# A change to a kernel

A Trainium2 kernel in raw Bass. Each change is traced through the code before it is run; then its result is given, and at the end why.

## The inputs

From the reference program:

~~~python
kernel_name = 'mk_adj_ffn_d2_adj_r2_067f51'
~~~

The reference program's inputs, by name, type and shape:

~~~text
x: float32 [2048, 256]
adj: float32 [2048, 2048]
L0_gnn_W_sa: float32 [256, 256]
L0_gnn_a_sa: float32 [1, 512]
L0_gnn_W_gcnb: float32 [256, 256]
L0_gnn_b_gcnb: float32 [256]
L0_gnn_Wa: float32 [1, 512]
L0_gnn_ba: float32 [1]
L0_gnn_Wb: float32 [1, 512]
L0_gnn_bb: float32 [1]
L0_ffn_gate_w: float32 [256, 8]
L0_ffn_gate_b: float32 [8]
L0_ffn_w1: float32 [8, 256, 1024]
L0_ffn_b1: float32 [8, 1024]
L0_ffn_w2: float32 [8, 1024, 256]
L0_ffn_b2: float32 [8, 256]
L1_gnn_W: float32 [4, 64, 64]
L1_gnn_V: float32 [4, 2, 64, 1]
L1_gnn_enc_bn_gamma: float32 [256]
L1_gnn_enc_bn_beta: float32 [256]
L1_gnn_enc_mlp_W: float32 [256, 256]
L1_gnn_enc_mlp_b: float32 [256]
L1_gnn_enc_mlp_bn_gamma: float32 [256]
L1_gnn_enc_mlp_bn_beta: float32 [256]
L1_gnn_dec_mlp_W: float32 [256, 256]
L1_gnn_dec_mlp_b: float32 [256]
L1_gnn_dec_mlp_bn_gamma: float32 [256]
L1_gnn_dec_mlp_bn_beta: float32 [256]
L1_ffn_Wg: float32 [256, 8]
L1_ffn_bg: float32 [8]
L1_ffn_W1: float32 [8, 256, 1024]
L1_ffn_b1: float32 [8, 1024]
L1_ffn_W2: float32 [8, 1024, 256]
L1_ffn_b2: float32 [8, 256]
~~~

## The kernel

This version passes the check below. Parts that the changes do not touch are left out, as marked.

~~~python
from contextlib import ExitStack
import concourse.bass as bass
from concourse import mybir
F32 = mybir.dt.float32
BF16 = mybir.dt.bfloat16
F32R = mybir.dt.float32r
I32 = mybir.dt.int32
U32 = mybir.dt.uint32
ALU = mybir.AluOpType
ACT = mybir.ActivationFunctionType
AX_X = mybir.AxisListType.X
P = 128
N = 2048
NT = N // P
D = 256
KC = D // P
E = 8
F = 1024
FT = F // P
TOP = 2
BLK = 256
BT = BLK // P
NB = (TOP * N + E * (BLK - 1)) // BLK
ST = NB * BT
# ... lines 25 to 28 left out
ds = bass.ds
# ... lines 30 to 33 left out
class Shared:
    pass
class Chain:
    def __init__(self, eng, sem):
        self.eng, self.sem, self.count = eng, sem, 0
    def did(self, ins):
        ins.then_inc(self.sem, 1)
        self.count += 1
    def settle(self):
        self.eng.wait_ge(self.sem, self.count)
    def link(self, ins):
        self.did(ins)
        self.settle()
# ... lines 47 to 51 left out
def layer_norm_vector(k, dve, chain, var_ready, std_ready, tile_ready, x_ready=None):
# ... lines 53 to 60 left out
    chain.settle()
    v.tensor_scalar(k.ln_var[:], k.ln_mv[:, :, 1], LN_EPS, None, ALU.add).then_inc(var_ready, 1)
    dve.wait_ge(std_ready, 1)
    chain.link(v.reciprocal(k.ln_rstd[:], k.ln_std[:]))
    rstd_of(chain, v, k.ln_rstd[:], k.ln_var[:], k.ln_tmp[:], None)
    for n in range(NT):
        v.tensor_scalar(k.xn[:, n, :], k.x[:, n, :], k.ln_mv[:, n, 0:1], k.ln_rstd[:, n:n + 1],
                        ALU.subtract, ALU.mult).then_inc(tile_ready, 1)
# ... lines 69 to 75 stand in the diff
            pe.wait_ge(pair_sb, q - 1)
        for c in range(KC):
            for t in range(2):
# ... lines 79 to 84 stand in the diff
        k.nc.scalar.activation(k.xnT[:, :, q * 2 * P:(q + 1) * 2 * P],
                               ps[:, q % 2, :].rearrange("p (c t) -> p c t", c=KC), ACT.Copy).then_inc(pair_sb, 1)
def phase_load(k, I):
    nc = k.nc
    RING = 4
    with ExitStack() as ctx:
        adj_rows = ctx.enter_context(nc.sbuf_tensor("adj_rows", [P, RING, N], F32))
        vec_rows = ctx.enter_context(nc.sbuf_tensor("vec_rows", [VEC_ROWS, P], F32))
# ... lines 93 to 99 left out
        ps_xn = ctx.enter_context(nc.psum_tensor("ps_xn_a", [P, 2, 512], F32))
# ... lines 101 to 105 left out
        vec_ps, vec_sb, b1_sb, b1_out = k.sem("vec_ps"), k.sem("vec_sb"), k.sem("b1_sb"), k.sem("b1_out")
        dve_done, var_ready, std_ready = k.sem("dve_done_a"), k.sem("var_a"), k.sem("std_a")
        tile_ready, pair_ps, pair_sb = k.sem("tile_a"), k.sem("pair_ps_a"), k.sem("pair_sb_a")
# ... lines 109 to 123 left out
        with nc.Block() as block:
            @block.sync
            def _(sp):
                for q in range(4):
                    sp.dma_start(k.x[:, 4 * q:4 * q + 4, :], xv[:, 4 * q:4 * q + 4, :]).then_inc(x_in[q], 16)
                def load(i, u, first):
                    if not first:
                        sp.wait_ge(adj_ps, (i - RING + 1) * GR)
                    sp.dma_start(adj_rows[:, u, :], I["adj"][ds(i * P, P), :]).then_inc(adj_in[u], 16)
# ... lines 133 to 137 left out
                sp.wait_ge(b1_sb, 2)
                sp.dma_start(k.b1_dram, b1_cols[:]).then_inc(b1_out, 16)
                sp.wait_ge(b1_out, 16)
            @block.gpsimd
            def _(pool):
# ... lines 143 to 150 left out
                g.iota(iota_i[:], pattern=[[1, P]], base=0, channel_multiplier=0).then_inc(consts, 1)
                g.iota(lane_i[:], pattern=[[1, 1]], base=1, channel_multiplier=1).then_inc(consts, 1)
                g.iota(tile_i[:], pattern=[[1, TOP * NT]], base=0, channel_multiplier=0).then_inc(consts, 1)
                g.iota(spare_i[:], pattern=[[P, ST]], base=TOP * N + 1, channel_multiplier=1).then_inc(consts, 1)
                pool.wait_ge(consts, 8)
                g.tensor_copy(k.iota[:], iota_i[:]).then_inc(consts, 1)
                g.tensor_copy(k.lane_id[:], lane_i[:]).then_inc(consts, 1)
                g.tensor_copy(k.tile_id[:].rearrange("p c n -> p (c n)"), tile_i[:]).then_inc(consts, 1)
                g.tensor_copy(k.spare[:], spare_i[:]).then_inc(consts, 1)
            @block.scalar
            def _(act):
# ... lines 162 to 164 left out
                act.dma_start(b1_rows[:, 0, :], I["L0_ffn_b1"].rearrange("e (m p) -> (e m) p", p=P)).then_inc(rows_in, 16)
                act.dma_start(b1_rows[:, 1, :], I["L1_ffn_b1"].rearrange("e (m p) -> (e m) p", p=P)).then_inc(rows_in, 16)
# ... lines 167 to 172 left out
                for l in range(2):
                    nc.scalar.activation(b1_cols[:, l, :], ps_vec[:, 128 + 64 * l:192 + 64 * l], ACT.Copy).then_inc(b1_sb, 1)
# ... lines 175 to 206 left out
            def _(dve):
                chain = Chain(dve, dve_done)
                layer_norm_vector(k, dve, chain, var_ready, std_ready, tile_ready, x_in)
                with dve.Fori(0, NT) as i:
                    for g in (1, 3):
                        dve.wait_ge(adj_ps, i * GR + g + 1)
                        nc.vector.tensor_copy(k.adjT[:, 4 * g:4 * g + 4, ds(i * P, P)],
                                              ps_adj[:, g, :].rearrange("p (j t) -> p j t", j=4)).then_inc(adj_sb_dve, 1)
# ... lines 215 to 219 left out
def phase_gnn0(k, I):
    nc = k.nc
    HALF = NT // 2
# ... lines 223 to 225 left out
    with ExitStack() as ctx:
        def sb(name, shape, dt=F32):
            return ctx.enter_context(nc.sbuf_tensor(name, shape, dt))
# ... lines 229 to 251 left out
        with ExitStack() as pctx, nc.Block() as block:
# ... lines 253 to 256 left out
            def _(dve):
# ... lines 258 to 275 left out
                for n in range(NT):
# ... lines 277 to 280 left out
                    v.tensor_tensor(conv_lo[:, n, :], ps_c[:, n % 2, 0:W], conv_hi[:, n, :].bitcast(F32), ALU.subtract).then_inc(proj_sb, 1)
# ... lines 282 to 302 left out
            def _(act):
                for n in range(NT):
                    act.wait_ge(proj_ps, n + 1)
                    nc.scalar.activation(hA[:, n, 0:D], ps_h[:, n % 2, 0:D], ACT.Copy).then_inc(proj_h, 1)
                for q in range(4):
                    act.wait_ge(left_ps, q + 1)
                    nc.scalar.activation(s_left[:, q * 512:(q + 1) * 512], ps_left[:, q, :], ACT.Copy).then_inc(left_sb, 1)
        with ExitStack() as pctx, nc.Block() as block:
            ps = pctx.enter_context(nc.psum_tensor("ps_half", [P, HALF, 512], F32))
# ... lines 312 to 336 left out
            AHEAD = RING - 1
            @block.scalar
            def _(act):
# ... lines 340 to 355 left out
                for half in range(2):
                    for j in range(NT):
# ... lines 358 to 362 left out
                        if NT - 1 - AHEAD <= j:
                            step = j - (NT - 1 - AHEAD)
# ... lines 365 to 378 left out
            def _(dve):
                v = nc.vector
                def leaky(half, j):
# ... lines 382 to 384 left out
                    v.scalar_tensor_tensor(out=ebuf[:, j % RING, :], in0=zbuf[:, j % 2, :], scalar=0.01,
                                           in1=zbuf[:, j % 2, :], op0=ALU.mult, op1=ALU.max).then_inc(leaky_ready, 1)
                def mask_edge(half, j):
                    dve.wait_ge(exp_ready, half * NT + j + 1)
                    v.tensor_tensor(ebuf[:, j % RING, :], ebuf[:, j % RING, :], k.adjT[:, j, half * HW_:(half + 1) * HW_],
                                    ALU.mult).then_inc(edge_ready, 1)
                def conv_out(half):
                    for i in range(HALF):
                        dve.wait_ge(conv_ps, half * HALF + i + 1)
                        v.tensor_tensor(b[:, i, :], ps[:, i, 0:D], k.b_gcnb[:], ALU.add)
                        v.tensor_tensor(gate[:, i, :], ps[:, i, D:W], small[:, half * HALF + i, 1:3], ALU.add).then_inc(conv_sb, 1)
# ... lines 396 to 398 left out
                def half_end(half):
                    dve.wait_ge(gate_ready, half + 1)
                    v.tensor_scalar(gate[:], gate[:], 0.5, 0.5, ALU.mult, ALU.add).then_inc(half_chain, 1)
                    dve.wait_ge(edge_used, (half + 1) * NT)
                    v.tensor_scalar(inv[:], ps[:, :, D:D + 1].rearrange("p i o -> p (i o)"), 1e-5, None, ALU.add).then_inc(half_chain, 1)
# ... lines 404 to 406 left out
                    v.tensor_tensor(inv[:], inv[:], gate[:, :, 0], ALU.mult).then_inc(half_chain, 1)
                    dve.wait_ge(half_chain, half * 4 + 4)
                    for i in range(HALF):
                        if half:
                            dve.wait_ge(x_done, (half - 1) * HALF + i + 1)
                        v.tensor_scalar(a[:, i, :], ps[:, i, 0:D], inv[:, i:i + 1], None, ALU.mult).then_inc(att_sb, 1)
                    for i in range(HALF):
                        dve.wait_ge(att_sb, HALF + half * HALF + i + 1)
                        v.scalar_tensor_tensor(out=a[:, i, :], in0=b[:, i, :], scalar=gate[:, i, 1:2], in1=a[:, i, :],
                                               op0=ALU.mult, op1=ALU.add).then_inc(mix_ready, 1)
                    for i in range(HALF):
                        dve.wait_ge(sig_ready, half * HALF + i + 1)
                        v.tensor_scalar(a[:, i, :], a[:, i, :], 0.5, 0.5, ALU.mult, ALU.add).then_inc(sum_ready, 1)
# ... lines 420 to 429 left out
            def _(pool):
                for n in range(NT):
                    pool.wait_ge(sum_ready, n + 1)
                    nc.gpsimd.tensor_tensor(k.x[:, n, :], k.x[:, n, :], a[:, n % HALF, :], ALU.add).then_inc(x_done, 1)
def block_norm(k, name):
    nc = k.nc
    with ExitStack() as ctx, nc.Block() as block:
        ps_xn = ctx.enter_context(nc.psum_tensor("ps_xn_" + name, [P, 2, 512], F32))
        dve_done, var_ready, std_ready = k.sem("dve_done_" + name), k.sem("var_" + name), k.sem("std_" + name)
        tile_ready, pair_ps, pair_sb = k.sem("tile_" + name), k.sem("pair_ps_" + name), k.sem("pair_sb_" + name)
        @block.vector
        def _(dve):
            layer_norm_vector(k, dve, Chain(dve, dve_done), var_ready, std_ready, tile_ready)
        @block.scalar
        def _(act):
            layer_norm_sqrt(k, act, var_ready, std_ready)
            transpose_xn_scalar(k, act, ps_xn, pair_ps, pair_sb)
# ... lines 447 to 453 stand in the diff
        def sb(nm, shape, dt=F32):
            return ctx.enter_context(nc.sbuf_tensor(f"{nm}_{name}", shape, dt))
        prob = sb("prob", [P, NT, E])
        stat = sb("stat", [P, NT])
        top = sb("top", [P, NT, E])
        top_i = sb("top_i", [P, NT, E], U32)
        pick = sb("pick", [P, NT, TOP])
        hot = sb("hot", [P, TOP, NT, E])
        both = sb("both", [P, NT, E])
        ahead = sb("ahead", [P, 2, NT, E])
        total = sb("total", [P, NT, E])
        blocks = sb("blocks", [P, E])
        ends = sb("ends", [P, 2, E])
# ... lines 467 to 474 stand in the diff
        holder, token_f, wrap = sb("holder", [P, ST]), sb("token_f", [P, ST]), sb("wrap", [P, ST])
        ps_i = ctx.enter_context(nc.psum_tensor("ps_i" + name, [P, 512], F32))
        expert_f = sb("expert_f", [P, NB])
        ps_l = ctx.enter_context(nc.psum_tensor("ps_l" + name, [P, 512], F32))
        ps_c = ctx.enter_context(nc.psum_tensor("ps_c" + name, [P, 2, 512], F32))
# ... lines 480 to 506 stand in the diff
                    act.wait_ge(diff_ready, 1)
                    nc.scalar.activation(k.pair_w[:, :, 1], k.pair_w[:, :, 1], ACT.Exp).then_inc(diff_exp, 1)
# ... lines 509 to 514 stand in the diff
                over_e = lambda t: t.rearrange("p (n o) -> p n o", o=1).to_broadcast([P, NT, E])
                link(v.tensor_tensor(prob[:], ps_l[:, 0:NT * E].rearrange("p (n e) -> p n e", e=E),
                                     k.gate_b[:, layer, :].rearrange("p (o e) -> p o e", o=1).to_broadcast([P, NT, E]), ALU.add))
                link(v.tensor_reduce(stat[:], prob[:], AX_X, ALU.max))
                v.tensor_tensor(prob[:], prob[:], over_e(stat[:]), ALU.subtract).then_inc(shifted, 1)
                dve.wait_ge(exped, 1)
                link(v.tensor_reduce(stat[:], prob[:], AX_X, ALU.add))
                link(v.reciprocal(stat[:], stat[:]))
# ... lines 523 to 535 left out
                if layer == 0:
                    v.tensor_tensor(k.pair_w[:, :, 1], top[:, :, 1], top[:, :, 0], ALU.subtract).then_inc(diff_ready, 1)
# ... lines 538 to 553 left out
                    side = 1 - side
                link(v.tensor_scalar(expert_f[:, 0:E], k.iota[:, 0:E], float(BLK), None, ALU.mult))
                link(v.tensor_tensor(cmp8[:], ahead[:, side, NT - 1, :].rearrange("p (e o) -> p e o", o=1).to_broadcast([P, E, E]),
                                     expert_f[:, 0:E].rearrange("p (o b) -> p o b", o=1).to_broadcast([P, E, E]), ALU.is_gt))
                link(v.tensor_reduce(blocks[:], cmp8[:], AX_X, ALU.add))
                link(v.tensor_copy(ends[:, 0], blocks[:]))
                es = 0
                for sh in (1, 2, 4):
# ... lines 562 to 567 stand in the diff
                link(v.tensor_tensor(total[:], total[:], blocks[:].rearrange("p (o e) -> p o e", o=1).to_broadcast([P, NT, E]), ALU.add))
                link(v.tensor_tensor(total[:], total[:], ps_c[:, 0, 0:NT * E].rearrange("p (n e) -> p n e", e=E), ALU.add))
# ... lines 570 to 594 stand in the diff
                link(v.tensor_scalar(wrap[:], holder[:], 0.0, None, ALU.is_equal))
                link(v.tensor_tensor(wrap[:], wrap[:], k.spare[:], ALU.mult))
                chain.did(v.scalar_tensor_tensor(out=k.row_of[:], in0=wrap[:], scalar=-1.0, in1=holder[:], op0=ALU.add, op1=ALU.add))
                link(v.tensor_scalar(token_f[:], holder[:], -1.0, 0.0, ALU.add, ALU.max))
# ... lines 599 to 614 stand in the diff
    PAIRS = FT // 2
# ... lines 616 to 627 stand in the diff
        hid = sb("hid", [P, FT, BLK])
        hid_hi, hid_lo = sb("hid_hi", [P, FT, BLK], F32R), sb("hid_lo", [P, FT, BLK], F32R)
        res = sb("res", [P, 2, BT, D])
        ps_t = ctx.enter_context(nc.psum_tensor("ps_t" + name, [P, 512], F32))
# ... lines 632 to 671 stand in the diff
                    pe.wait_ge(rows_in[u], 16 * BT * (past + 1))
                    if one:
                        pe.wait_ge(rows_split, b)
                    for c in range(KC):
                        for s in range(BT):
                            ins = nc.tensor.transpose(ps_t[:, c * BLK + s * P:c * BLK + (s + 1) * P],
                                                      rows[:, u, s, c * P:(c + 1) * P], k.ident[:])
                    ins.then_inc(turned, 1)
                def products(b, u, past, one, more):
                    pe.wait_ge(rows_split, b + 1)
                    for m in range(FT):
                        if m % HC == 0:
                            pe.wait_ge(w1_split, b * 2 + m // HC + 1)
                        if one and m % 2 == 0:
                            pe.wait_ge(hid_full, (b - 1) * FT + m + 2)
# ... lines 687 to 694 left out
                    for m in range(FT):
                        if m % HC == 0:
                            pe.wait_ge(w2_split, b * 2 + m // HC + 1)
                        if m % 2 == 0:
                            pe.wait_ge(hid_split, b * PAIRS + m // 2 + 1)
                        for s in range(BT):
                            if one and m == 0:
                                pe.wait_ge(y_sb, (b - 1) * BT + s + 1)
# ... lines 703 to 715 left out
            def _(act):
                def high_w1(b, u, past, one):
                    act.wait_ge(w1_in[u], 32 * (past + 1))
                    for h in range(2):
# ... lines 720 to 722 left out
                        nc.scalar.activation(w1_hi[:, :, chunk], w1_sb[:, u, :, chunk], ACT.Copy).then_inc(w1_high, 1)
                def high_w2(b, u, past, h, one):
                    act.wait_ge(w2_in[u], 32 * (past + 1))
# ... lines 726 to 728 left out
                    nc.scalar.activation(w2_hi[:, chunk, :], w2_sb[:, u, chunk, :], ACT.Copy).then_inc(w2_high, 1)
# ... lines 730 to 734 left out
                def step(b, u, past, one, two, more=True):
                    for m in range(FT):
                        if m % 2 == 0:
                            act.wait_ge(hid_ps, b * PAIRS + m // 2 + 1)
                            if one:
                                act.wait_ge(hid_split, (b - 1) * PAIRS + m // 2 + 1)
                        nc.scalar.activation(hid[:, m, :], ps_h[:, m, :], ACT.Relu, bias=b1_sb[:, u, m:m + 1]).then_inc(hid_full, 1)
                        if m == 3:
                            high_w2(b, u, past, 1, one)
                    if more:
                        high_rows(b + 1, 1 - u, one)
                        high_w1(b + 1, 1 - u, past + u, True)
                        high_w2(b + 1, 1 - u, past + u, 0, True)
# ... lines 748 to 757 left out
            def _(dve):
                v = nc.vector
                def low_rows(b, u):
                    dve.wait_ge(rows_high, b + 1)
                    hi, lo = (t[:, u].rearrange("p c t -> p (c t)") for t in (rows_hi, rows_lo))
                    v.tensor_tensor(lo, ps_t[:], hi.bitcast(F32), ALU.subtract).then_inc(rows_split, 1)
                def low_w1(b, u, past):
                    for h in range(2):
                        dve.wait_ge(w1_high, b * 2 + h + 1)
                        chunk = slice(h * HC * P, (h + 1) * HC * P)
                        v.tensor_tensor(w1_lo[:, :, chunk], w1_sb[:, u, :, chunk], w1_hi[:, :, chunk].bitcast(F32),
                                        ALU.subtract).then_inc(w1_split, 1)
                def low_w2(b, u, h):
                    dve.wait_ge(w2_high, b * 2 + h + 1)
                    chunk = slice(h * HC, (h + 1) * HC)
                    v.tensor_tensor(w2_lo[:, chunk, :], w2_sb[:, u, chunk, :], w2_hi[:, chunk, :].bitcast(F32),
                                    ALU.subtract).then_inc(w2_split, 1)
                def step(b, u, past, one, two, more=True):
                    for q in range(PAIRS):
                        pair = slice(2 * q, 2 * q + 2)
                        dve.wait_ge(hid_full, b * FT + 2 * q + 2)
# ... lines 779 to 782 left out
                        v.tensor_tensor(hid_lo[:, pair, :], hid[:, pair, :], hid_hi[:, pair, :].bitcast(F32),
                                        ALU.subtract).then_inc(hid_split, 1)
# ... lines 785 to 790 left out
                    dve.wait_ge(w2_in[u], 32 * (past + 1))
                    dve.wait_ge(y_ps, b * 2 + 2)
                    if two:
                        dve.wait_ge(res_out[u], 16 * BT * past)
                    for s in range(BT):
                        v.tensor_tensor(res[:, u, s, :], ps_y[:, s, 0:D], b2_sb[:, u, :], ALU.add).then_inc(y_sb, 1)
# ... lines 797 to 806 left out
            def _(pool):
                def pick_tokens(b, u, two):
                    if two:
                        pool.wait_ge(turned, b - 1)
                    nc.gpsimd.tensor_copy(token_now[:, u, :], k.token_of[:, ds(b * BT, BT)]).then_inc(picked, 1)
# ... lines 812 to 815 left out
                def step(b, u, past, two, left=3):
                    pool.wait_ge(picked, b + (3 if left >= 2 else 1 + left))
                    if two:
                        pool.wait_ge(res_out[u], 16 * BT * past)
                    nc.gpsimd.tensor_copy(row_now[:, u, :], k.row_of[:, ds(b * BT, BT)]).then_inc(rows_picked, 1)
# ... lines 821 to 823 left out
                    pool.wait_ge(y_sb, (b + 1) * BT)
# ... lines 825 to 844 left out
def phase_combine(k, layer, out=None):
# ... lines 846 to 852 left out
        results = k.results[0:TOP * N, :].rearrange("(c n p) d -> p c n d", c=TOP, p=P)
        @block.scalar
        def _(act):
            for q in range(NT // FOUR):
                if q >= RING:
                    act.wait_ge(added, TOP * FOUR * (q - RING + 1))
                for c in range(TOP):
                    act.dma_start(got[:, q % RING, c], results[:, c, FOUR * q:FOUR * q + FOUR, :]).then_inc(fetched[q % RING], 16)
        @block.vector
        def _(dve):
            for q in range(NT // FOUR):
                dve.wait_ge(fetched[q % RING], 16 * TOP * (q // RING + 1))
                for c in range(TOP):
                    for t in range(FOUR):
                        n = FOUR * q + t
                        if c:
                            dve.wait_ge(added, TOP * FOUR * q + t + 1)
                        nc.vector.scalar_tensor_tensor(out=k.x[:, n, :], in0=got[:, q % RING, c, t, :], scalar=k.pair_w[:, n, c:c + 1],
                                                       in1=k.x[:, n, :], op0=ALU.mult, op1=ALU.add).then_inc(added, 1)
# ... lines 872 to 874 left out
            def _(sp):
                for q in range(4):
                    sp.wait_ge(added, TOP * 4 * (q + 1))
                    sp.dma_start(ov[:, 4 * q:4 * q + 4, :], k.x[:, 4 * q:4 * q + 4, :]).then_inc(stored, 16)
                sp.wait_ge(stored, 64)
def phase_gnn1_project(k, I, g):
    nc = k.nc
    with ExitStack() as ctx, nc.Block() as block:
        def sb(name, shape, dt=F32):
            return ctx.enter_context(nc.sbuf_tensor(name, shape, dt))
# ... lines 885 to 901 left out
        def _(sp):
            sp.dma_start(head_w[:], I["L1_gnn_W"].rearrange("(c g) d e -> (g d) c e", g=2)).then_inc(w_in, 16)
            for half in range(2):
                sp.dma_start(head_v[half * DH:(half + 1) * DH].rearrange("p c s e -> p c (s e)"),
                             I["L1_gnn_V"].rearrange("(c g) s e o -> g c (s e o)", g=2)[half:half + 1].to_broadcast([DH, KC, 2 * DH])).then_inc(w_in, 16)
            sp.dma_start(mlp_rows[:, 0], I["L1_gnn_enc_mlp_W"].rearrange("(c p) n -> p c n", p=P)).then_inc(w_in, 16)
            sp.dma_start(mlp_rows[:, 1], I["L1_gnn_dec_mlp_W"].rearrange("(c p) n -> p c n", p=P)).then_inc(w_in, 16)
            sp.dma_start(k.x_dram, k.x[:]).then_inc(x_away, 16)
            sp.wait_ge(x_away, 16)
        @block.gpsimd
        def _(pool):
            nc.gpsimd.memset(f1w[:], 0.0).then_inc(zeroed, 1)
            nc.gpsimd.memset(own_w[:], 0.0).then_inc(zeroed, 1)
            nc.gpsimd.memset(g.near[:, :, DH:2 * DH], 1.0).then_inc(ones_ready, 1)
            pool.wait_ge(ones_ready, 1)
# ... lines 917 to 968 left out
        def _(act):
            s = nc.scalar
            for l in range(2):
                act.wait_ge(turned, l + 1)
                s.activation(g.mlp_wT[:, l].rearrange("p c n -> p (c n)"), ps_w[:, 0, :], ACT.Copy).then_inc(turned_sb, 1)
            act.wait_ge(turned, 3)
            s.activation(g.head_wT[:].rearrange("p c n -> p (c n)"), ps_w[:, 1, 0:KC * P], ACT.Copy).then_inc(turned_sb, 1)
            for h in range(H):
                for q in range(4):
                    act.wait_ge(f1_ps, 4 * h + q + 1)
                    s.activation(g.f1[:, h, q * 512:(q + 1) * 512], ps_f[:, q, :], ACT.Copy).then_inc(f1_sb, 1)
def phase_attend(k, g, name, first):
# ... lines 981 to 990 left out
    with ExitStack() as ctx, nc.Block() as block:
        ps = ctx.enter_context(nc.psum_tensor("ps_att_" + name, [P, 2, N], F32))
# ... lines 993 to 997 left out
        def _(sp):
            with sp.Fori(0, H // 2) as hp:
                for q in range(2):
                    for j in KEPT:
                        m = nth_kept(q, j)
                        if first:
                            sp.wait_ge(edge_ready, hp * (2 * NT) + (q * NT + j + 1))
                            sp.dma_start(k.kept_dram[ds(hp * (2 * M) + m, 1)].rearrange("o p t -> p (o t)"), g.kept[:, m % 2, :]).then_inc(kept_moved[m % 2], 16)
                        else:
                            sp.wait_ge(kept_free, hp * (2 * M) + (m + 1))
                            sp.dma_start(g.kept[:, m % 2, :], k.kept_dram[ds(hp * (2 * M) + m, 1)].rearrange("o p t -> p (o t)")).then_inc(kept_moved[m % 2], 16)
            for u in range(2):
                sp.wait_ge(kept_moved[u], 16 * H * M // 2)
# ... lines 1011 to 1030 left out
        def _(pool):
            with pool.Fori(0, H // 2) as hp:
                for i, (q, j) in enumerate(steps):
                    qq, jj = steps[i - g.RING]
                    wrap = 1 if i < g.RING else 0
                    if jj in computed:
                        pool.wait_ge(edge_free, hp * (2 * C) + (nth(qq, jj) - wrap * 2 * C + 1 + g.RING))
                    else:
                        pool.wait_ge(kept_free, hp * (2 * M) + (nth_kept(qq, jj) - wrap * 2 * M + 1 + 2))
                    nc.gpsimd.tensor_copy(g.near[:, j % g.RING, 0:DH], k.xn[:, j, ds((hp * 2 + q) * DH, DH)]).then_inc(near_ready, 1)
# ... lines 1041 to 1066 left out
        def _(dve):
# ... lines 1068 to 1071 left out
            def copy_out(hp, q):
# ... lines 1073 to 1077 left out
                else:
                    chunks = lambda t, odd: t.rearrange("p (a b t) -> p a b t", b=2, t=512)[:, :, odd, :]
                    for odd in range(2):
                        ins = v.tensor_tensor(chunks(k.xnT[rows, hp, :], odd), chunks(ps[odd * DH:(odd + 1) * DH, q, :], odd),
# ... lines 1082 to 1117 left out
def phase_mlp(k, g, name, layer, pre_gamma, bias, gamma):
# ... lines 1119 to 1121 left out
    with ExitStack() as ctx, nc.Block() as block:
        stats = ctx.enter_context(nc.sbuf_tensor("stats_" + name, [P, KC, N // CH, 6], F32))
        mv = ctx.enter_context(nc.sbuf_tensor("mv_" + name, [P, KC, 2], F32))
        var = ctx.enter_context(nc.sbuf_tensor("var_" + name, [P, KC], F32))
        std = ctx.enter_context(nc.sbuf_tensor("std_" + name, [P, KC], F32))
# ... lines 1127 to 1129 left out
        ps = ctx.enter_context(nc.psum_tensor("ps_mlp_" + name, [P, KC, N], F32))
        dve_done, var_ready, std_ready = k.sem("dve_done_" + name), k.sem("var_" + name), k.sem("std_" + name)
# ... lines 1132 to 1135 left out
        past = len(pieces) if pre_elu else 0
# ... lines 1137 to 1140 left out
            def _(sp):
                sp.dma_start(k.x[:], k.x_dram).then_inc(x_back, 16)
                sp.wait_ge(x_back, 16)
        @block.vector
        def _(dve):
# ... lines 1146 to 1179 left out
            else:
# ... lines 1181 to 1183 left out
                for q, c in pieces:
                    x = part(k.xnT, q, c)
                    v.tensor_scalar(x, x, scale[:, c:c + 1], shift[:, c:c + 1], ALU.mult, ALU.add).then_inc(x_ready, 1)
# ... lines 1187 to 1195 left out
            for i in range(len(pieces)):
# ... lines 1197 to 1200 left out
                dve.wait_ge(neg_exp, past + i + 1)
# ... lines 1202 to 1213 left out
        def _(act):
# ... lines 1215 to 1219 left out
            else:
                act.wait_ge(var_ready, 1)
                s.activation(std[:], var[:], ACT.Sqrt).then_inc(std_ready, 1)
            def add_bias(i):
                q, c = pieces[i]
                act.wait_ge(mlp_ps, i + 1)
                s.activation(part(high, q, c), part(ps, q, c), ACT.Identity, bias=k.vec[:, bias + c:bias + c + 1]).then_inc(biased, 1)
            add_bias(0)
            for i, (q, c) in enumerate(pieces):
                if i + 1 < len(pieces):
                    add_bias(i + 1)
                act.wait_ge(neg_ready, past + i + 1)
                s.activation(part(low, q, c), part(low, q, c), ACT.Exp).then_inc(neg_exp, 1)
            act.wait_ge(var_ready, 1 if pre_elu else 2)
            s.activation(std[:], var[:], ACT.Sqrt).then_inc(std_ready, 1)
        @block.gpsimd
        def _(pool):
            for i, (q, c) in enumerate(pieces):
                pool.wait_ge(upper_ready, i + 1)
                y = part(high, q, c)
                nc.gpsimd.tensor_tensor(y, y, part(k.xnT, q, c), ALU.add).then_inc(sum_ready, 1)
        @block.tensor
        def _(pe):
            for q, c in pieces:
                pe.wait_ge(x_ready, KC * (q + 1))
                for kc in range(KC):
                    ins = nc.tensor.matmul(part(ps, q, c), g.mlp_wT[:, layer, kc, c * P:(c + 1) * P], part(k.xnT, q, kc),
                                           start=(kc == 0), stop=(kc == KC - 1))
                ins.then_inc(mlp_ps, 1)
def phase_back(k, g):
    nc = k.nc
    with ExitStack() as ctx, nc.Block() as block:
        ps = ctx.enter_context(nc.psum_tensor("ps_back", [P, 4, 512], F32))
        back_ps, back_sb = k.sem("back_ps"), k.sem("back_sb")
        @block.tensor
        def _(pe):
            for n in range(NT):
                if n >= 4:
                    pe.wait_ge(back_sb, n - 3)
                for c in range(KC):
                    ins = nc.tensor.matmul(ps[:, n % 4, c * P:(c + 1) * P], k.xnT[:, c, n * P:(n + 1) * P], g.head_wT[:, c, :],
                                           start=True, stop=True)
                ins.then_inc(back_ps, 1)
        @block.scalar
        def _(act):
            for n in range(NT):
                act.wait_ge(back_ps, n + 1)
                nc.scalar.activation(k.xn[:, n, :], ps[:, n % 4, 0:D], ACT.Copy).then_inc(back_sb, 1)
def phase_residual(k):
    nc = k.nc
    with ExitStack() as ctx, nc.Block() as block:
        ps = ctx.enter_context(nc.psum_tensor("ps_res", [P, 4, 512], F32))
        res_ps, res_sb = k.sem("res_ps"), k.sem("res_sb")
        @block.tensor
        def _(pe):
            for n in range(NT):
                if n >= 4:
                    pe.wait_ge(res_sb, n - 3)
                for c in range(KC):
                    ins = nc.tensor.transpose(ps[:, n % 4, c * P:(c + 1) * P], k.xnT[:, c, n * P:(n + 1) * P], k.ident[:])
                ins.then_inc(res_ps, 1)
        @block.vector
        def _(dve):
            for n in range(NT):
                dve.wait_ge(res_ps, n + 1)
                nc.vector.tensor_tensor(k.x[:, n, :], k.x[:, n, :], ps[:, n % 4, 0:D], ALU.add).then_inc(res_sb, 1)
def gnn1(k, I):
    nc = k.nc
    with ExitStack() as ctx:
        def sb(name, shape, dt=F32):
            return ctx.enter_context(nc.sbuf_tensor(name, shape, dt))
# ... lines 1291 to 1310 left out
def build(nc, I, out, stop=99):
    with ExitStack() as ctx:
        def sb(name, shape, dt=F32):
            return ctx.enter_context(nc.sbuf_tensor(name, shape, dt))
# ... lines 1315 to 1323 left out
        k.sem = new_sem
        k.xn_dram = nc.dram_tensor("xn_dram", [N, D], F32).ap()
        k.results = nc.dram_tensor("results", [TOP * N + NB * BLK, D], F32).ap()
        k.b1_dram = nc.dram_tensor("b1_dram", [P, 2, E * FT], F32).ap()
        k.x = sb("x", [P, NT, D])
        k.xn = sb("xn", [P, NT, D])
        k.xnT = sb("xnT", [P, KC, N])
        k.adjT = sb("adjT", [P, NT, N], BF16)
        k.ident, k.ones, k.before = sb("ident", [P, P]), sb("ones", [P, P]), sb("before", [P, P])
        k.iota = sb("iota", [P, P])
        k.lane_id, k.tile_id, k.spare = sb("lane_id", [P, 1]), sb("tile_id", [P, TOP, NT]), sb("spare", [P, ST])
        k.vec = sb("vec", [P, VEC_ROWS])
        k.gate_w, k.gate_b = sb("gate_w", [P, 2, KC, E]), sb("gate_b", [P, 2, E])
        k.ln_stats, k.ln_mv = sb("ln_stats", [P, NT, 6]), sb("ln_mv", [P, NT, 2])
        k.ln_var, k.ln_std, k.ln_rstd, k.ln_tmp = (sb(n, [P, NT]) for n in ("ln_var", "ln_std", "ln_rstd", "ln_tmp"))
        k.pair_w = sb("pair_w", [P, NT, TOP])
# ... lines 1340 to 1345 stand in the diff
            k.b_gcnb = gctx.enter_context(nc.sbuf_tensor("b_gcnb", [P, D], F32))
            k.type_bias = gctx.enter_context(nc.sbuf_tensor("type_bias", [P, 2], F32))
            phase_load(k, I)
# ... lines 1349 to 1358 stand in the diff
        if stop > 5:
# ... lines 1360 to 1368 stand in the diff
          "L1_gnn_enc_bn_gamma", "L1_gnn_enc_bn_beta", "L1_gnn_enc_mlp_W", "L1_gnn_enc_mlp_b", "L1_gnn_enc_mlp_bn_gamma",
          "L1_gnn_enc_mlp_bn_beta", "L1_gnn_dec_mlp_W", "L1_gnn_dec_mlp_b", "L1_gnn_dec_mlp_bn_gamma", "L1_gnn_dec_mlp_bn_beta",
          "L1_ffn_Wg", "L1_ffn_bg", "L1_ffn_W1", "L1_ffn_b1", "L1_ffn_W2", "L1_ffn_b2"]
def kernel(**inputs):
    import numpy as np
    import concourse.bacc as bacc
    from concourse.bass_utils import run_bass_kernel_spmd
# ... lines 1376 to 1385 left out
~~~

## The check

Each version is built for the chip and then run in the instruction-level simulator with its race detector on. The run must end, and the outputs must be finite and agree with the reference within bounds. A version can fail by a data race, a semaphore race, a deadlock, NaN or inf, wrong values, a read of memory that it has not written, or a refusal by the build. The simulator fills memory that was never written with NaN and refuses most reads of bytes that still belong to an earlier tile. The race detector takes semaphore waits and drains, with what follows from them, as order. Queue order serves between TensorE's matmuls and transposes, except in the row-tile case below; on another engine it does not order a compute instruction's write after an earlier compute instruction's read, whatever the distance. It also counts as data races, when nothing orders them, two engines on one PSUM bank and 32-partition quadrant, reads included; two matmuls from different row tiles of one tiling mode into one bank and quadrant; and two Pool instructions in which different Q7 cores both read or both write the same 16 partitions, the cores being counted from each operand's start partition. A wait on an engine's compute instruction covers its earlier compute instructions. Most reads of SBUF or PSUM bytes last written under another tensor's name are refused, padding included.

## Change 1, to the kernel above

~~~diff
--- before.py
+++ after.py
@@ -69,7 +69,7 @@
 def layer_norm_sqrt(k, act, var_ready, std_ready):
     act.wait_ge(var_ready, 1)
     k.nc.scalar.activation(k.ln_std[:], k.ln_var[:], ACT.Sqrt).then_inc(std_ready, 1)
-def transpose_xn_tensor(k, pe, ps, tile_ready, pair_ps, pair_sb):
+def transpose_xn_tensor(k, pe, ps, tile_ready, pair_ps, pair_sb, use=None):
     for q in range(NT // 2):
         pe.wait_ge(tile_ready, 2 * q + 2)
         if q >= 2:
@@ -79,6 +79,8 @@
                 ins = k.nc.tensor.transpose(ps[:, q % 2, c * 2 * P + t * P:c * 2 * P + (t + 1) * P],
                                             k.xn[:, 2 * q + t, c * P:(c + 1) * P], k.ident[:])
         ins.then_inc(pair_ps, 1)
+        if use is not None and q:
+            use(q - 1)
 def transpose_xn_scalar(k, act, ps, pair_ps, pair_sb):
     for q in range(NT // 2):
         act.wait_ge(pair_ps, q + 1)
@@ -447,7 +449,32 @@
         @block.tensor
         def _(pe):
             transpose_xn_tensor(k, pe, ps_xn, tile_ready, pair_ps, pair_sb)
-def phase_route(k, layer):
+def expert_weights(k, layer, I):
+    name = f"x{layer}"
+    w = Shared()
+    w.first, w.second, w.b2 = ((I["L0_ffn_w1"], I["L0_ffn_w2"], I["L0_ffn_b2"]) if layer == 0 else
+                               (I["L1_ffn_W1"], I["L1_ffn_W2"], I["L1_ffn_b2"]))
+    w.layer = layer
+    w.w1_sb = k.xn[:].rearrange("p (u c m) d -> p u c (m d)", u=2, c=KC)
+    w.w2_sb = k.xnT[:].rearrange("p u (m d) -> p u m d", d=D)
+    w.w1_in = [k.sem(f"w1_in{u}_{name}") for u in range(2)]
+    w.w2_in = [k.sem(f"w2_in{u}_{name}") for u in range(2)]
+    return w
+def load_expert(k, w, sp, b, u, before_w1=None, before_b1=None, before_w2=None, before_b2=None):
+    e = sp.value_load(k.expert[0:1, ds(b, 1)], min_val=0, max_val=E - 1)
+    if before_w1:
+        sp.wait_ge(*before_w1)
+    sp.dma_start(w.w1_sb[:, u], w.first[ds(e, 1)].rearrange("o (c p) f -> p (o c) f", p=P)).then_inc(w.w1_in[u], 16)
+    if before_b1:
+        sp.wait_ge(*before_b1)
+    sp.dma_start(k.b1_sb[:, u, :], k.b1_dram[:, w.layer, ds(e * FT, FT)]).then_inc(w.w1_in[u], 16)
+    if before_w2:
+        sp.wait_ge(*before_w2)
+    sp.dma_start(w.w2_sb[:, u], w.second[ds(e, 1)].rearrange("o (m p) d -> p (o m) d", p=P)).then_inc(w.w2_in[u], 16)
+    if before_b2:
+        sp.wait_ge(*before_b2)
+    sp.dma_start(k.b2_sb[:, u, :], w.b2[ds(e, 1), :].to_broadcast([P, D])).then_inc(w.w2_in[u], 16)
+def phase_route(k, layer, w):
     nc = k.nc
     name = f"r{layer}"
     with ExitStack() as ctx:
@@ -467,8 +494,7 @@
         cmp8 = sb("cmp8", [P, E, E])
         cmpb = sb("cmpb", [P, NB, E])
         slot_f, place = sb("slot_f", [P, TOP, NT]), sb("place", [P, TOP, NT])
-        step_f = sb("step_f", [P, ST + 1])
-        reach = sb("reach", [P, TOP, NT, ST + 1])
+        tile = sb("tile", [P, TOP, NT])
         at_tile = sb("at_tile", [P, TOP, NT, ST])
         tile_hot = sb("tile_hot", [P, TOP, NT, 2, ST], BF16)
         lane_hot = sb("lane_hot", [P, TOP, NT, P], BF16)
@@ -480,27 +506,38 @@
         logit_ps, shifted, exped = k.sem("logit_ps_" + name), k.sem("shifted_" + name), k.sem("exped_" + name)
         hot_ready, count_ps, diff_ready, diff_exp = (k.sem(s + name) for s in ("hot_", "count_ps_", "diff_", "diff_exp_"))
         dve_done, lanes_ready, holder_ps = k.sem("dve_done_" + name), k.sem("lanes_" + name), k.sem("holder_ps_" + name)
-        xn_out = k.sem("xn_out_" + name)
+        xn_out, at_tile_ready, tile_hot_ready, expert_ready = (k.sem(s + name) for s in ("xn_out_", "at_tile_", "tile_hot_", "expert_"))
+        ln_done, var_ready, std_ready = k.sem("ln_done_" + name), k.sem("var_" + name), k.sem("std_" + name)
+        tile_ready, pair_ps, pair_sb = k.sem("tile_" + name), k.sem("pair_ps_" + name), k.sem("pair_sb_" + name)
+        ps_xn = ctx.enter_context(nc.psum_tensor("ps_xn_" + name, [P, 2, 512], F32))
         flat = lambda t: t.rearrange("p n e -> p (n e)")
+        over = lambda t, n: t.rearrange("p c (n o) -> p c n o", o=1).to_broadcast([P, TOP, NT, n])
         with nc.Block() as block:
             @block.tensor
             def _(pe):
-                for n in range(NT):
-                    for c in range(KC):
-                        ins = nc.tensor.matmul(ps_l[:, n * E:(n + 1) * E], k.xnT[:, c, n * P:(n + 1) * P],
-                                               k.gate_w[:, layer, c, :], start=(c == 0), stop=(c == KC - 1))
-                ins.then_inc(logit_ps, 1)
+                def logits(q):
+                    pe.wait_ge(pair_sb, q + 1)
+                    for n in (2 * q, 2 * q + 1):
+                        for c in range(KC):
+                            ins = nc.tensor.matmul(ps_l[:, n * E:(n + 1) * E], k.xnT[:, c, n * P:(n + 1) * P],
+                                                   k.gate_w[:, layer, c, :], start=(c == 0), stop=(c == KC - 1))
+                    return ins
+                transpose_xn_tensor(k, pe, ps_xn, tile_ready, pair_ps, pair_sb, logits)
+                logits(NT // 2 - 1).then_inc(logit_ps, 1)
                 pe.wait_ge(hot_ready, 1)
                 nc.tensor.matmul(ps_c[:, 0, 0:NT * E], k.before[:], flat(both[:]), start=True, stop=True)
                 nc.tensor.matmul(ps_c[:, 1, 0:NT * E], k.ones[:], flat(both[:]), start=True, stop=True).then_inc(count_ps, 1)
                 for c in range(TOP):
                     pe.wait_ge(lanes_ready, c + 1)
+                    pe.wait_ge(tile_hot_ready, 1)
                     for n in range(NT):
                         ins = nc.tensor.matmul(ps_i[:, 0:2 * ST], lane_hot[:, c, n, :], tile_hot[:, c, n].rearrange("p h t -> p (h t)"),
                                                start=(c == 0 and n == 0), stop=(c == TOP - 1 and n == NT - 1))
                 ins.then_inc(holder_ps, 1)
             @block.scalar
             def _(act):
+                layer_norm_sqrt(k, act, var_ready, std_ready)
+                transpose_xn_scalar(k, act, ps_xn, pair_ps, pair_sb)
                 act.wait_ge(shifted, 1)
                 nc.scalar.activation(flat(prob[:]), flat(prob[:]), ACT.Exp).then_inc(exped, 1)
                 if layer == 0:
@@ -509,6 +546,7 @@
             @block.vector
             def _(dve):
                 v = nc.vector
+                layer_norm_vector(k, dve, Chain(dve, ln_done), var_ready, std_ready, tile_ready)
                 chain = Chain(dve, dve_done)
                 link = chain.link
                 dve.wait_ge(logit_ps, 1)
@@ -562,6 +600,11 @@
                     chain.did(v.tensor_copy(ends[:, 1 - es, 0:sh], ends[:, es, 0:sh]))
                     link(v.tensor_tensor(ends[:, 1 - es, sh:E], ends[:, es, sh:E], ends[:, es, 0:E - sh], ALU.add))
                     es = 1 - es
+                link(v.tensor_tensor(cmpb[:], k.iota[:, 0:NB].rearrange("p (b o) -> p b o", o=1).to_broadcast([P, NB, E]),
+                                     ends[:, es].rearrange("p (o e) -> p o e", o=1).to_broadcast([P, NB, E]), ALU.is_ge))
+                link(v.tensor_reduce(expert_f[:], cmpb[:], AX_X, ALU.add))
+                link(v.tensor_scalar(expert_f[:], expert_f[:], float(E - 1), None, ALU.min))
+                v.tensor_copy(k.expert[:], expert_f[:]).then_inc(expert_ready, 1)
                 link(v.tensor_tensor(blocks[:], ends[:, es], blocks[:], ALU.subtract))
                 link(v.tensor_scalar(blocks[:], blocks[:], float(BLK), None, ALU.mult))
                 link(v.tensor_tensor(total[:], ahead[:, side], total[:], ALU.subtract))
@@ -570,25 +613,19 @@
                 for c in range(TOP):
                     link(v.tensor_tensor(hot[:, c], hot[:, c], total[:], ALU.mult))
                     link(v.tensor_reduce(slot_f[:, c, :], hot[:, c], AX_X, ALU.add))
-                chain.did(v.tensor_scalar(step_f[:], k.iota[:, 0:ST + 1], float(P), None, ALU.mult))
+                link(v.tensor_scalar(tile[:], slot_f[:], 1.0 / P, -(P - 1) / (2.0 * P), ALU.mult, ALU.add))
+                link(v.tensor_scalar(tile[:], tile[:], float(3 * 2 ** 22), None, ALU.add))
+                link(v.tensor_scalar(tile[:], tile[:], -float(3 * 2 ** 22), None, ALU.add))
+                chain.did(v.scalar_tensor_tensor(out=place[:], in0=tile[:], scalar=-float(P), in1=slot_f[:], op0=ALU.mult, op1=ALU.add))
+                v.tensor_tensor(at_tile[:], over(tile[:], ST),
+                                k.iota[:, 0:ST].rearrange("p (c n t) -> p c n t", c=1, n=1).to_broadcast([P, TOP, NT, ST]),
+                                ALU.is_equal).then_inc(at_tile_ready, 1)
+                dve.wait_ge(at_tile_ready, 1)
+                chain.did(v.tensor_scalar(tile_hot[:, :, :, 0, :], at_tile[:], k.lane_id[:, 0:1], None, ALU.mult))
                 chain.settle()
-                over = lambda t, n: t.rearrange("p c (n o) -> p c n o", o=1).to_broadcast([P, TOP, NT, n])
-                link(v.tensor_tensor(reach[:], over(slot_f[:], ST + 1),
-                                     step_f[:].rearrange("p (c n t) -> p c n t", c=1, n=1).to_broadcast([P, TOP, NT, ST + 1]), ALU.is_ge))
-                chain.did(v.tensor_tensor(at_tile[:], reach[:, :, :, 0:ST], reach[:, :, :, 1:ST + 1], ALU.subtract))
-                link(v.tensor_reduce(place[:], reach[:], AX_X, ALU.add))
-                chain.did(v.tensor_scalar(tile_hot[:, :, :, 0, :], at_tile[:], k.lane_id[:, 0:1], None, ALU.mult))
-                chain.did(v.tensor_tensor(tile_hot[:, :, :, 1, :], at_tile[:], over(k.tile_id[:], ST), ALU.mult))
-                link(v.tensor_scalar(place[:], place[:], -float(P), float(P), ALU.mult, ALU.add))
-                link(v.tensor_tensor(place[:], place[:], slot_f[:], ALU.add))
                 for c in range(TOP):
                     v.tensor_tensor(lane_hot[:, c], place[:, c, :].rearrange("p (n o) -> p n o", o=1).to_broadcast([P, NT, P]),
                                     k.iota[:].rearrange("p (o t) -> p o t", o=1).to_broadcast([P, NT, P]), ALU.is_equal).then_inc(lanes_ready, 1)
-                link(v.tensor_tensor(cmpb[:], k.iota[:, 0:NB].rearrange("p (b o) -> p b o", o=1).to_broadcast([P, NB, E]),
-                                     ends[:, es].rearrange("p (o e) -> p o e", o=1).to_broadcast([P, NB, E]), ALU.is_ge))
-                link(v.tensor_reduce(expert_f[:], cmpb[:], AX_X, ALU.add))
-                link(v.tensor_scalar(expert_f[:], expert_f[:], float(E - 1), None, ALU.min))
-                link(v.tensor_copy(k.expert[:], expert_f[:]))
                 dve.wait_ge(holder_ps, 1)
                 link(v.tensor_copy(token_f[:], ps_i[:, 0:ST]))
                 link(v.scalar_tensor_tensor(out=holder[:], in0=ps_i[:, ST:2 * ST], scalar=float(P), in1=token_f[:], op0=ALU.mult, op1=ALU.add))
@@ -599,16 +636,27 @@
                 link(v.tensor_scalar(wrap[:], token_f[:], float(N), -float(N), ALU.is_ge, ALU.mult))
                 link(v.tensor_tensor(token_f[:], token_f[:], wrap[:], ALU.add))
                 link(v.tensor_copy(k.token_of[:], token_f[:]))
+            @block.gpsimd
+            def _(pool):
+                pool.wait_ge(at_tile_ready, 1)
+                nc.gpsimd.tensor_tensor(tile_hot[:, :, :, 1, :], at_tile[:], over(k.tile_id[:], ST), ALU.mult).then_inc(tile_hot_ready, 1)
             @block.sync
             def _(sp):
-                sp.dma_start(k.xn_dram.rearrange("(n p) d -> p n d", p=P), k.xn[:]).then_inc(xn_out, 16)
-                sp.wait_ge(xn_out, 16)
+                xd = k.xn_dram.rearrange("(n p) d -> p n d", p=P)
+                for q in range(4):
+                    sp.wait_ge(tile_ready, 4 * q + 4)
+                    sp.dma_start(xd[:, 4 * q:4 * q + 4, :], k.xn[:, 4 * q:4 * q + 4, :]).then_inc(xn_out, 16)
+                sp.wait_ge(xn_out, 64)
+                sp.wait_ge(logit_ps, 1)
+                sp.wait_ge(expert_ready, 1)
+                for b in range(2):
+                    load_expert(k, w, sp, b, b)
 def split_products(nc, out, w_parts, x_parts, start, stop):
     (w_hi, w_lo), (x_hi, x_lo) = w_parts, x_parts
     nc.tensor.matmul(out, w_hi, x_hi, start=start, stop=False)
     nc.tensor.matmul(out, w_hi, x_lo, start=False, stop=False)
     return nc.tensor.matmul(out, w_lo, x_hi, start=False, stop=stop)
-def phase_experts(k, layer, w1, w2, b2):
+def phase_experts(k, layer, w):
     nc = k.nc
     name = f"x{layer}"
     HC = FT // 2
@@ -616,12 +664,9 @@
     with ExitStack() as ctx:
         def sb(nm, shape, dt=F32):
             return ctx.enter_context(nc.sbuf_tensor(f"{nm}_{name}", shape, dt))
-        w1_sb = k.xn[:].rearrange("p (u c m) d -> p u c (m d)", u=2, c=KC)
-        w2_sb = k.xnT[:].rearrange("p u (m d) -> p u m d", d=D)
+        w1_sb, w2_sb, w1_in, w2_in, b1_sb, b2_sb = w.w1_sb, w.w2_sb, w.w1_in, w.w2_in, k.b1_sb, k.b2_sb
         w1_hi, w1_lo = sb("w1_hi", [P, KC, F], F32R), sb("w1_lo", [P, KC, F], F32R)
         w2_hi, w2_lo = sb("w2_hi", [P, FT, D], F32R), sb("w2_lo", [P, FT, D], F32R)
-        b1_sb = sb("b1", [P, 2, FT])
-        b2_sb = sb("b2", [P, 2, D])
         rows = sb("rows", [P, 2, BT, D])
         token_now, row_now = sb("token_now", [P, 2, BT], I32), sb("row_now", [P, 2, BT], I32)
         rows_hi, rows_lo = sb("rows_hi", [P, 2, KC, BLK], F32R), sb("rows_lo", [P, 2, KC, BLK], F32R)
@@ -632,40 +677,21 @@
         ps_h = ctx.enter_context(nc.psum_tensor("ps_h" + name, [P, FT, BLK], F32))
         ps_y = ctx.enter_context(nc.psum_tensor("ps_y" + name, [P, BT, 512], F32))
         rows_in = [k.sem(f"rows_in{u}_{name}") for u in range(2)]
-        w1_in = [k.sem(f"w1_in{u}_{name}") for u in range(2)]
-        w2_in = [k.sem(f"w2_in{u}_{name}") for u in range(2)]
         res_out = [k.sem(f"res_out{u}_{name}") for u in range(2)]
         turned, rows_high, rows_split = (k.sem(s + name) for s in ("turned_", "rows_high_", "rows_split_"))
         w1_high, w1_split, w2_high, w2_split = (k.sem(s + name) for s in ("w1_high_", "w1_split_", "w2_high_", "w2_split_"))
         hid_ps, hid_full, hid_high, hid_split = (k.sem(s + name) for s in ("hid_ps_", "hid_full_", "hid_high_", "hid_split_"))
         y_ps, y_sb = k.sem("y_ps_" + name), k.sem("y_sb_" + name)
         picked, rows_picked = k.sem("picked_" + name), k.sem("rows_picked_" + name)
-        def run(step, eng):
-            step(0, 0, 0, False, False)
-            step(1, 1, 0, True, False)
-            with eng.Fori(1, NB // 2) as g:
-                step(g * 2, 0, g, True, True)
-                step(g * 2 + 1, 1, g, True, True)
-            if NB % 2:
-                step(NB - 1, 0, NB // 2, True, True)
         with nc.Block() as block:
             @block.sync
             def _(sp):
-                def step(b, u, past, one, two):
-                    e = sp.value_load(k.expert[0:1, ds(b, 1)], min_val=0, max_val=E - 1)
-                    if two:
-                        sp.wait_ge(w1_split, (b - 1) * 2)
-                    sp.dma_start(w1_sb[:, u], w1[ds(e, 1)].rearrange("o (c p) f -> p (o c) f", p=P)).then_inc(w1_in[u], 16)
-                    if two:
-                        sp.wait_ge(hid_full, (b - 1) * FT)
-                    sp.dma_start(b1_sb[:, u, :], k.b1_dram[:, layer, ds(e * FT, FT)]).then_inc(w1_in[u], 16)
-                    if two:
-                        sp.wait_ge(w2_split, (b - 1) * 2)
-                    sp.dma_start(w2_sb[:, u], w2[ds(e, 1)].rearrange("o (m p) d -> p (o m) d", p=P)).then_inc(w2_in[u], 16)
-                    if two:
-                        sp.wait_ge(y_sb, (b - 1) * BT)
-                    sp.dma_start(b2_sb[:, u, :], b2[ds(e, 1), :].to_broadcast([P, D])).then_inc(w2_in[u], 16)
-                run(step, sp)
+                def step(b, u):
+                    load_expert(k, w, sp, b, u, (w1_split, (b - 1) * 2), (hid_full, (b - 1) * FT), (w2_split, (b - 1) * 2), (y_sb, (b - 1) * BT))
+                with sp.Fori(1, NB // 2) as g:
+                    step(g * 2, 0)
+                    step(g * 2 + 1, 1)
+                step(NB - 1, 0)
             @block.tensor
             def _(pe):
                 def turn(b, u, past, one):
@@ -1340,6 +1366,7 @@
         k.token_of = sb("token_of", [P, ST], I32)
         k.row_of = sb("row_of", [P, ST], I32)
         k.expert = sb("expert", [P, NB], I32)
+        k.b1_sb, k.b2_sb = sb("b1_sb", [P, 2, FT]), sb("b2_sb", [P, 2, D])
         with ExitStack() as gctx:
             k.w_cat = gctx.enter_context(nc.sbuf_tensor("w_cat", [P, KC, 2 * D + 6], F32))
             k.a_sa = gctx.enter_context(nc.sbuf_tensor("a_sa", [P, 2 * D], F32))
@@ -1349,10 +1376,10 @@
             if stop > 1:
                 phase_gnn0(k, I)
         if stop > 2:
-            block_norm(k, "n1")
-            phase_route(k, 0)
+            weights = expert_weights(k, 0, I)
+            phase_route(k, 0, weights)
         if stop > 3:
-            phase_experts(k, 0, I["L0_ffn_w1"], I["L0_ffn_w2"], I["L0_ffn_b2"])
+            phase_experts(k, 0, weights)
         if stop > 4:
             phase_combine(k, 0)
             clear_sems()
@@ -1360,9 +1387,9 @@
             block_norm(k, "n2")
             gnn1(k, I)
         if stop > 6:
-            block_norm(k, "n3")
-            phase_route(k, 1)
-            phase_experts(k, 1, I["L1_ffn_W1"], I["L1_ffn_W2"], I["L1_ffn_b2"])
+            weights = expert_weights(k, 1, I)
+            phase_route(k, 1, weights)
+            phase_experts(k, 1, weights)
             phase_combine(k, 1, out)
 INPUTS = ["x", "adj", "L0_gnn_W_sa", "L0_gnn_a_sa", "L0_gnn_W_gcnb", "L0_gnn_b_gcnb", "L0_gnn_Wa", "L0_gnn_ba", "L0_gnn_Wb", "L0_gnn_bb",
           "L0_ffn_gate_w", "L0_ffn_gate_b", "L0_ffn_w1", "L0_ffn_b1", "L0_ffn_w2", "L0_ffn_b2", "L1_gnn_W", "L1_gnn_V",
~~~

### Trace

1. Hunks in order.
 - `transpose_xn_tensor` gains `use`, called with q-1 after pair q's transposes.
 - `expert_weights` and `load_expert` take the weight views (`w1_sb` over `k.xn`, `w2_sb` over `k.xnT`), four semaphores and the four loads out of phase_experts.
 - phase_route drops `step_f` and `reach`, adds `tile`, ten semaphores and `ps_xn` (2 banks), and absorbs the layer norm and transposes. `logits(q)` runs per pair.
 - The expert computation moves earlier and increments `expert_ready`.
 - Tile and place come from rounding. Half of `tile_hot` moves to Pool.
 - SP stores xn in four parts, then loads the experts of blocks 0 and 1.
 - phase_experts loses `run` and the first two loads; its SP loops over b = 2..22.
 - `build` gets persistent `b1_sb` and `b2_sb`; `block_norm` goes for n1 and n3.

2. PSUM in phase_route. `ps_i` takes 1 bank, `ps_l` 1, `ps_c` 2 and `ps_xn` 2: six of eight. Each logit group writes 8 columns of `ps_l` with `start` at c=0 and finishes c=1 before the next n opens, so clearing the bank's bits does not hurt a finished group; the Trainium skill's PSUM page says that only bits are cleared, not data.

3. Does the PE/ACT pairing hang or collide? Trip q=0 waits `tile_ready` 2, transposes into bank 0 and raises `pair_ps` to 1; `use` is skipped. Trip q=1 fills bank 1, then `logits(0)` waits `pair_sb` 1, which ACT gives after `pair_ps` 1. Trip q=2 waits `pair_sb` 1, so bank 0 has been read; then `logits(1)` waits 2. Trip q=7 waits 6, fills bank 1, and `logits(6)` waits 7. The closing `logits(7)` waits 8, which follows `pair_ps` 8, already issued. No cycle exists, and ACT reads only a bank that PE is not filling. `logit_ps` is raised by the final matmul alone, so DVE touches `ps_l` only then.

4. Layer norm in the same block. DVE writes `ln_var`, ACT waits `var_ready` 1, DVE waits `std_ready` 1. ACT issues the square root, the eight copies and then `act.wait_ge(shifted, 1)`; DVE reaches `shifted` after `logit_ps`, which needs only those copies. The two `Chain` objects use separate semaphores, `ln_done` and `dve_done`, so their counts do not mix.

5. Are the loads over `k.xn` and `k.xnT` safe? Readers of xn are PE's transposes and four stores; `xn_out` 64 is the full count of all four. Readers of xnT are the logit matmuls; `logit_ps` 1 comes from the last and covers earlier PE instructions. ACT's writes of xnT are ordered through PE's `pair_sb` 8. DVE's writes of xn are ordered by `sp.wait_ge(tile_ready, 16)` on the fourth store. Nothing later in this block reads xn or xnT. `sp.wait_ge(logit_ps, 1)` closes it.

6. View shapes: xn has 16 x 256 per partition; `(u c m)` = 2 x 2 x 4 and (m d) = 1024 = F. xnT's 2048 per u is 8 x 256. Both equal the old views.

7. `k.expert`. `cmpb` needs final `ends[:, es]`, linked in the preceding loop. `expert_f` was last read by `cmp8`, also linked before the reduction overwrites it. The copy increments `expert_ready` by 1, and SP waits 1 before `value_load`. `expert_f` is not written again.

8. Rounding. For slot = 128k + r, the first line gives k + (2r - 127)/256, between k - 127/256 and k + 127/256. That is exact in fp32 and never a tie. Adding 3·2^22 = 12582912 lands where fp32 spacing is 1, so each separately written instruction rounds to k; subtracting gives k. Place is slot - 128k = r. Examples: slot 0 gives tile 0, place 0; slot 127 gives 0.496, tile 0, place 127; slot 128 gives tile 1, place 0. The old `reach` difference gave the same one-hot values. All three in-place steps are linked.

9. `at_tile` and `tile_hot`. `at_tile` reads linked `tile` and raises `at_tile_ready` to 1; DVE waits before reading, Pool also. DVE writes index 0 of the h axis, Pool index 1: runs of 46 bf16, interleaved but byte-disjoint. Does PE know both? `tile_hot_ready` 1 covers Pool; `lanes_ready` 1 comes from a later DVE instruction after `chain.settle()`, covering DVE's half and `place`. Pool's operands are all SBUF with three free dims, its only compute instruction here, so no pair of Pool instructions can conflict. Every byte of `tile_hot` is thus written before the matmuls.

10. Loads that outlive the block. The targets are `k.xn`, `k.xnT`, `k.b1_sb`, `k.b2_sb`, all allocated in `build`, none released with phase_route. Each u gets 16 + 16 on `w1_in[u]` and likewise on `w2_in[u]`; the first ACT wait is 32·(0+1), the full sum, and DVE waits `w2_in` 32 before reading `b2_sb`. The semaphores are created outside both phases, and `clear_sems()` runs only after phase_combine of layer 0, when all were consumed. Could b1 be read early? ACT reads it only after `high_w1` waits.

11. Remaining SP loop. NB = 6136 // 256 = 23, so Fori 1..10 covers b = 2..21 and the tail is b = 22, u = 0. At b = 2: `w1_split` 2, `hid_full` 8, `w2_split` 2, `y_sb` 2, as the removed code waited. Each implies block 0's use of slot 0 is over, hence its completion wait too. At b = 22 the values are 42, 168, 42, 42, all reached by block 20. Blocks 0 and 1 needed no such waits, being first users.

12. Was `run` used elsewhere? ACT, DVE and PE carry `more`, Pool carries `left`, so their calls need more than `run` passes; the calls themselves are in omitted lines. `over` is now defined before the blocks that use it.

13. Space. phase_route loses 6016 + 188 bytes and gains 128. phase_experts is unchanged, its two bias tiles merely moving to `build`. The GNN phases gain 64 + 2048 = 2112 bytes; their totals cannot be formed from the printed lines. Semaphores rise by three per layer, total also unseen.

14. Weighing. No printed line leaves an access unordered, a count unreachable or a value changed. The riskiest new access is the expert load over `k.xn` and `k.xnT` while routing continues, closed by `sp.wait_ge(xn_out, 64)` with `sp.wait_ge(logit_ps, 1)`. What stays open is space in the GNN phases and semaphore supply, both small growths. The forecast is that the version should pass.

Verdict before the run: it passes the check (chance of passing: 82 in 100).

### Result

The version passed the check.

## Why change 1 passed

A near version produced NaN or inf:

~~~text
NonfiniteError: results has 3840 nan elements, 2.9296875%
~~~

From that version to this one:

~~~diff
--- before.py
+++ after.py
@@ -615,6 +615,6 @@
                     link(v.tensor_reduce(slot_f[:, c, :], hot[:, c], AX_X, ALU.add))
                 link(v.tensor_scalar(tile[:], slot_f[:], 1.0 / P, -(P - 1) / (2.0 * P), ALU.mult, ALU.add))
-                link(v.tensor_scalar(tile[:], tile[:], float(2 ** 23), None, ALU.add))
-                link(v.tensor_scalar(tile[:], tile[:], -float(2 ** 23), None, ALU.add))
+                link(v.tensor_scalar(tile[:], tile[:], float(3 * 2 ** 22), None, ALU.add))
+                link(v.tensor_scalar(tile[:], tile[:], -float(3 * 2 ** 22), None, ALU.add))
                 chain.did(v.scalar_tensor_tensor(out=place[:], in0=tile[:], scalar=-float(P), in1=slot_f[:], op0=ALU.mult, op1=ALU.add))
                 v.tensor_tensor(at_tile[:], over(tile[:], ST),
~~~

The place most likely to break is the rounding of `slot_f` to a tile number. For slot 128k + r the first line gives k + (2r - 127)/256, never a tie. Adding `float(3 * 2 ** 22)` = 12582912 lands between 2^23 and 2^24, where fp32 spacing is 1 on both sides. So `tile` is exactly k and `place` is exactly r. This rule is fp32 arithmetic applied to the code's constants; the VectorE page gives "FP32 internal" compute.

With `float(2 ** 23)`, tile 0 puts a negative remainder just below 2^23, where spacing is 0.5. Slots 0 to 31 (-127/256 to -65/256) round to -0.5; slot 32 (-63/256) rounds to 0. A tile of -0.5 equals no entry of `k.iota`, so `at_tile` is zero for that pair. `holder` stays 0 there, `wrap` marks the slot spare, and `row_of` sends it to a spare row. The pair's own row of `k.results` is never written, and `phase_combine` reads it.

The message fits: 3840 elements are 15 rows of 256, and 2.9296875% makes the checked access 131072 elements, which is 128 x 4 x 256. That is likely one `got` load, holding 15 of the up to 32 lost rows.

On a chip. No chip run of this version is shown, and a pass in the simulator leaves that open.

The trace in hindsight. The forecast was right. Step 8 decided it: "lands where fp32 spacing is 1" is the very property that the near version lacked, and its samples include a negative remainder at slot 0. Step 14 ranks the expert loads as riskiest, though the known failure sat in the rounding; step 8 had already closed that.

Two small false steps. Step 1 says "adds `tile`, ten semaphores". The diff adds nine names in phase_route: three beside `xn_out`, which stood already, then `ln_done`, `var_ready`, `std_ready`, `tile_ready`, `pair_ps` and `pair_sb`. Step 13's net rise of three per layer is right, since `block_norm` made six. Step 8 speaks of "All three in-place steps", but the first writes `tile` from `slot_f`, so only two are in place; all three are linked, as it says.

Step 12 rested on left-out calls, and step 13 left space and semaphore supply open; the pass settles both for the build.

To carry over. When a change rounds by adding and subtracting a large fp32 constant, check the smallest inputs: if a value can be negative, a power of two such as 2^23 drops into a finer spacing, while 3·2^22 keeps spacing 1 on both sides.
